# A change to a kernel

A Trainium2 kernel in raw Bass. Each change is traced through the code before it is run; then its result is given, and at the end why.

## The inputs

From the reference program:

~~~python
kernel_name = 'mk_perceiver_d4_seqx_r4_c803b6'
~~~

The reference program's inputs, by name, type and shape:

~~~text
x: float32 [2, 256, 256]
ctx_1024: float32 [2, 4096, 256]
L0_xattn_Wk: float32 [256, 256]
L0_xattn_Wv: float32 [256, 256]
L0_xattn_bv: float32 [256]
L0_xattn_Wq: float32 [256, 256]
L0_xattn_bq: float32 [256]
L0_xattn_Wo: float32 [256, 256]
L0_xattn_bo: float32 [256]
L0_attn_Wq: float32 [256, 256]
L0_attn_bq: float32 [256]
L0_attn_Wk: float32 [256, 256]
L0_attn_bk: float32 [256]
L0_attn_Wv: float32 [256, 256]
L0_attn_bv: float32 [256]
L0_attn_dist_emb: float32 [1023, 16]
L0_ffn_w_router: float32 [256, 8]
L0_ffn_w_up: float32 [7, 256, 1024]
L0_ffn_w_gate: float32 [7, 256, 1024]
L0_ffn_w_down: float32 [7, 1024, 256]
L0_ffn_ws_up: float32 [256, 1024]
L0_ffn_ws_gate: float32 [256, 1024]
L0_ffn_ws_down: float32 [1024, 256]
L1_xattn_ln_m_g: float32 [256]
L1_xattn_ln_m_b: float32 [256]
L1_xattn_ln_l_g: float32 [256]
L1_xattn_ln_l_b: float32 [256]
L1_xattn_Wq: float32 [256, 1024]
L1_xattn_Wkv: float32 [256, 2048]
L1_xattn_Wout: float32 [1024, 256]
L1_attn_Wq: float32 [256, 256]
L1_attn_Wk: float32 [256, 256]
L1_attn_Wv: float32 [256, 256]
L1_attn_Wo: float32 [256, 256]
L1_attn_Wbet: float32 [256, 16]
L1_attn_Wf: float32 [256, 16]
L1_attn_norm_w: float32 [256]
L1_ffn_Wg: float32 [256, 8]
L1_ffn_bg: float32 [8]
L1_ffn_W1: float32 [8, 256, 1024]
L1_ffn_b1: float32 [8, 1024]
L1_ffn_W2: float32 [8, 1024, 256]
L1_ffn_b2: float32 [8, 256]
L2_xattn_Wq: float32 [256, 256]
L2_xattn_bq: float32 [256]
L2_xattn_Wk: float32 [256, 256]
L2_xattn_bk: float32 [256]
L2_xattn_Wv: float32 [256, 256]
L2_xattn_bv: float32 [256]
L2_xattn_Wo: float32 [256, 256]
L2_xattn_bo: float32 [256]
L2_attn_ln1_g: float32 [256]
L2_attn_ln1_b: float32 [256]
L2_attn_Wqkv: float32 [256, 768]
L2_attn_bqkv: float32 [768]
L2_attn_Wo: float32 [256, 256]
L2_attn_bo: float32 [256]
L2_attn_ln2_g: float32 [256]
L2_attn_ln2_b: float32 [256]
L2_attn_W1: float32 [256, 1024]
L2_attn_b1: float32 [1024]
L2_attn_W2: float32 [1024, 256]
L2_attn_b2: float32 [256]
L2_ffn_expert_embeddings: float32 [8, 256]
L2_ffn_first_linear: float32 [8, 512, 256]
L2_ffn_second_linear: float32 [8, 256, 512]
L3_xattn_Wq: float32 [256, 256]
L3_xattn_bq: float32 [256]
L3_xattn_Wk: float32 [256, 256]
L3_xattn_bk: float32 [256]
L3_xattn_Wv: float32 [256, 256]
L3_xattn_bv: float32 [256]
L3_xattn_Wo: float32 [256, 256]
L3_xattn_bo: float32 [256]
L3_attn_W_in: float32 [1024, 256]
L3_attn_conv_w: float32 [512, 4]
L3_attn_conv_b: float32 [512]
L3_attn_W_x: float32 [96, 512]
L3_attn_W_dt: float32 [512, 64]
L3_attn_b_dt: float32 [512]
L3_attn_A_log: float32 [512, 16]
L3_attn_D_param: float32 [512]
L3_attn_W_out: float32 [256, 512]
L3_ffn_gate_w: float32 [16, 256]
L3_ffn_ws_in: float32 [256, 256]
L3_ffn_vs_in: float32 [256, 256]
L3_ffn_ws_out: float32 [256, 256]
L3_ffn_e_win: float32 [16, 256, 128]
L3_ffn_e_vin: float32 [16, 256, 128]
L3_ffn_e_wout: float32 [16, 128, 256]
~~~

## The kernel

This version passes the check below. Parts that the changes do not touch are left out, as marked.

~~~python
import itertools
from contextlib import ExitStack, contextmanager
import numpy as np
import concourse.bass as bass
from concourse import mybir
ALU = mybir.AluOpType
ACT = mybir.ActivationFunctionType
F32 = mybir.dt.float32
BF16 = mybir.dt.bfloat16
U32 = mybir.dt.uint32
AX = mybir.AxisListType.X
P = 128
B = 2
S = 256
# ... lines 15 to 57 left out
    def sb(self, name, shape, dt=F32):
        return self.held.enter_context(self.nc.sbuf_tensor(name, shape, dt))
# ... lines 60 to 63 left out
def keep_busy(nc, k, room, n):
    for _ in range(n):
        nc.tensor.matmul(room, k.ident[:, :], k.ident[:, :], start=True, stop=True, skip_group_check=True)
# ... lines 67 to 202 left out
def project_residual(nc, k, srcT, w, name, chunks=KC, bias=None, held=None):
    with Tensors(nc) as t, stage(nc, name + "_load", name + "_mm", name + "_sum") as (block, load, mm, summed):
# ... lines 205 to 223 left out
        def _(dve):
            if bias is not None:
                dve.wait_ge(here, loads)
                for i in range(TT):
                    last = nc.vector.tensor_tensor(k.X[:, i, :], k.X[:, i, :], br[:, :], ALU.add)
# ... lines 229 to 233 left out
def context_attention_one_head(nc, k, d):
    KT = CTX // P
    STEPS = KT // 2
# ... lines 237 to 241 left out
    with Tensors(nc) as t:
# ... lines 243 to 315 left out
        with Tensors(nc) as u, stage(nc, *["l0_" + n for n in names]) as (block, *sems):
# ... lines 317 to 323 left out
            pr = u.sb("l0_pr", [P, 2, 2, S])
# ... lines 325 to 370 left out
            def _(pe):
# ... lines 372 to 385 left out
                def scores(b, s):
# ... lines 387 to 398 left out
                    for qt in range(QT if s < 2 else 0):
                        nc.tensor.matmul(pss[:, a % 2, :, qt * P:(qt + 1) * P], k.onesb[:, :],
                                         dg[:, b, qt, :].unsqueeze(1).broadcast_to([P, 2, P]), start=(qt == 0), stop=False,
                                         skip_group_check=True)
# ... lines 403 to 532 left out
        with Tensors(nc) as u, stage(nc, "l0_o_turned", "l0_o_copied", "l0_o_mm", "l0_o_sum", "l0_o_vo_mm", "l0_o_vo") as (
# ... lines 534 to 556 left out
            def _(act):
                act.wait_ge(vo_mm, 1)
                nc.scalar.copy(wvo[:, :, :], pvo[:, 0, :, :]).then_inc(vo_copied, 1)
                for c in range(KC):
                    act.wait_ge(turned, c + 1)
                    nc.scalar.copy(OT[:, c, :], flip[:, c, :]).then_inc(copied, 1)
            @block.vector
            def _(dve):
                dve.wait_ge(vo_mm, 1)
                nc.vector.tensor_tensor(bvo[:, :], pvo[:, 1, 0, :], bo[:, :], ALU.add).then_inc(summed, 1)
                dve.wait_ge(summed, 1)
                nc.vector.tensor_tensor(k.X[:, :, :], k.X[:, :, :], bvo[:, :].unsqueeze(1).broadcast_to([P, TT, D]), ALU.add).then_inc(summed, 1)
                dve.wait_ge(summed, 2)
# ... lines 570 to 572 left out
def linear_T(nc, k, srcT, dstT, w, name, bias=None, out_chunks=KC, in_chunks=KC):
    with Tensors(nc) as t, stage(nc, name + "_load", name + "_mm", name + "_ev") as (block, load, mm, ev):
# ... lines 575 to 594 left out
        def _(act):
            act.wait_ge(load, loads)
            for m in range(out_chunks):
# ... lines 598 to 600 left out
                else:
                    nc.scalar.copy(dstT[:, m, :], ps[:, m % 2, :]).then_inc(ev, 1)
# ... lines 603 to 635 left out
def context_share(nc, k, d, cx, first, last, sems):
# ... lines 637 to 644 left out
    class Share:
# ... lines 646 to 681 left out
        def products(pe, weights=()):
# ... lines 683 to 707 left out
            def subtract(n, part):
                q, m = divmod(n, KC)
                pe.wait_ge((read1, read2)[part], n + 1)
                nc.tensor.matmul(cx.psk[:, n % 4, :], k.less[:, :], cx.kst[:, q % SRING, m, part, :], start=False, stop=True,
                                 skip_group_check=True).then_inc((part1, part2)[part], 1)
# ... lines 713 to 745 left out
def narrow_attention(nc, k, d, pre, KPd, Vd, OT):
    hd, UH, NU, VW, RING = HD16, 4, 4, HD16 + 1, 4
    STEPS = CTX // P
    SCALE = float(hd) ** -0.5
    UNITS = B * NU
# ... lines 751 to 762 left out
    with Tensors(nc) as u, stage(nc, *[pre + "_" + n for n in names]) as (block, *sems):
        (w_here, wv_here, q_mm, q_act, part1, part2, sel_mm, sel_in, masked, masked_more, scratch_out, qs_in, kh_in0, kh_in1, ks_in0, ks_in1, v_in0, v_in1, cleared,
         ones_rows, ones_in, c_here0, c_here1, c_here2, c_here3, v_mm, v_ev, v_out0, v_out1, v_out2, turn, turn_read, wide, wide_read, peak, scored, exps, averaged, o_copied, chain) = sems
# ... lines 766 to 784 left out
        pr = u.sb(pre + "_pr", [P, RING, UH, S])
# ... lines 786 to 800 left out
        def _(sp):
            def stack(n, which=range(3)):
                b, c, half = where(n)
# ... lines 804 to 811 left out
            def leading(n):
                b, c, half = where(n)
                for x in range(2):
                    sp.dma_start(KH[64 * x:64 * x + 64, n % 2, :], KPd[b, c][0][64 * half:64 * half + 64]).then_inc(kh_in[n % 2], 16)
# ... lines 816 to 864 left out
        def _(pe):
# ... lines 866 to 965 left out
            for m in range(KC):
                for c in range(KC):
                    i = nc.tensor.matmul(pss[:, m, :], w[:, c, m * P:(m + 1) * P], k.NT[:, c, :], start=(c == 0), stop=(c == KC - 1),
                                         skip_group_check=True)
                i.then_inc(q_mm, 1)
            for part in range(2):
                for m in range(KC):
                    pe.wait_ge(q_act, KC * part + m + 1)
                    nc.tensor.matmul(pss[:, m, :], k.less[:, :], qp[:, part, m, :], start=False, stop=True,
                                     skip_group_check=True).then_inc((part1, part2)[part], 1)
# ... lines 976 to 1016 left out
        def _(act):
# ... lines 1018 to 1022 left out
            for i in range(3, 2 * NU, 2):
                act.wait_ge(sel_mm, i + 1)
                nc.scalar.copy(QM[:, i // 2, 1, :], pss[:, 3, :]).then_inc(masked_more, 1)
# ... lines 1026 to 1040 left out
        def _(dve):
            links, taken = [0], [0]
            def link(i):
                links[0] += 1
                i.then_inc(chain, 1)
                dve.wait_ge(chain, links[0])
# ... lines 1047 to 1138 left out
def latent_attention(nc, k, d, pre, OT):
    hd, RING, GROUPS = HD64, 6, B * 4
    UNITS = KC * GROUPS
    KT = (CTX + S) // P
    STEPS = KT // 2
# ... lines 1144 to 1153 left out
    with Tensors(nc) as u_, stage(nc, *[pre + "_" + n for n in names]) as (block, *sems):
        (c_here0, c_here1, c_here2, c_here3, c_here4, c_here5, c_here6, c_here7, w_here, q_mm, q_ev, k_mm, k_ev, v_mm, v_ev, k_cast, peaks, peak_read, diag, rows, row_in,
         seeded, scored, exps, averaged, o_copied, sum_dve, sum_pool, den, den_read, o_done, chain) = sems
# ... lines 1157 to 1170 left out
        pr = u_.sb(pre + "_pr", [P, RING, 2, 2, S])
# ... lines 1172 to 1198 left out
        def averages_in(r):
            steps = range(max(0, 4 * r - 2), 4 * r + 2)
            u = ends_in(r)
            last = 4 * r - 1 if not filled(r) else STEPS * (u + 1) - 1 if u is not None and STEPS * (u + 1) - 1 <= 4 * r else -1
# ... lines 1203 to 1265 left out
        def _(pe):
# ... lines 1267 to 1302 left out
            def peak_products(z, qt):
                g, pieces = of_slot(z)
                for x, (m, j) in enumerate(pieces):
                    n = 512 // len(pieces)
                    for h in range(2):
                        half = slice(64 * h, 64 * h + 64)
# ... lines 1309 to 1314 left out
            def scores(a):
# ... lines 1316 to 1318 left out
                for e in range(2):
                    kt = 2 * s + e
                    for h in range(2):
                        half = slice(64 * h, 64 * h + 64)
                        keys = K[half, m, kt * P:(kt + 1) * P] if kt < CTX // P else KL[half, g % 2, m, e * P:(e + 1) * P]
                        i = nc.tensor.matmul(pss[:, 2 * (a % 2) + h, e * S:(e + 1) * S], keys, Q[half, g % 2, m, :], start=False, stop=True,
                                             skip_group_check=True)
# ... lines 1326 to 1338 left out
            def denominators(u):
                pe.wait_ge(sum_dve, STEPS * (u + 1))
# ... lines 1341 to 1433 left out
        def _(act):
            def evict_keys(z):
# ... lines 1436 to 1439 left out
                nc.scalar.copy(into, psm[:, key_bank(z), :]).then_inc(k_ev, 1)
            def evict_values(v):
                act.wait_ge(v_mm, v + 1)
                nc.scalar.copy(V[:, v % VRING, :, :, :].rearrange("p t h e -> p (t h e)"), psm[:, 2, :]).then_inc(v_ev, 1)
            def take_rows(u, bank):
                act.wait_ge(rows, u + 1)
                nc.scalar.copy(neg[:, u % 2, :, :].rearrange("p h q -> p (h q)"), psm[:, bank, :]).then_inc(row_in, 1)
# ... lines 1447 to 1453 left out
            def exponentials(a):
                act.wait_ge(scored, a + 1)
                if a >= RING:
                    act.wait_ge(averaged, a - RING + 1)
                    act.wait_ge(sum_dve, a - RING + 1)
# ... lines 1459 to 1462 left out
            def take_denominators(u):
# ... lines 1464 to 1466 left out
                nc.scalar.copy(rec[:, :], psm[:, 2, 0:S]).then_inc(den_read, 1)
# ... lines 1468 to 1504 left out
        def _(dve):
            links = [0]
            def link(i):
                links[0] += 1
                i.then_inc(chain, 1)
                dve.wait_ge(chain, links[0])
# ... lines 1511 to 1537 left out
            def sum_step(a):
# ... lines 1539 to 1545 left out
                else:
                    dve.wait_ge(sum_dve, a)
                    i = nc.vector.tensor_tensor(acc[:, n, 0, :, :], acc[:, n, 0, :, :], pr[:, a % RING, :, 0, :], ALU.add)
                i.then_inc(sum_dve, 1)
# ... lines 1550 to 1605 left out
def experts(nc, k, pieces, name, n_experts, chunks, body, kind, weights, b1=None):
# ... lines 1607 to 1610 left out
    STEPS = body * chunks
    NR = 2
    with nc.Fori(0, n_experts // body) as it, Tensors(nc) as t:
        with stage(nc, *[name + f"_load{i}" for i in range(PIECES)], name + "_w", name + "_in", name + "_act", name + "_hid",
# ... lines 1615 to 1624 left out
            def w_in(s, part, c):
                p, half = divmod(s, 2)
                o = (part * KC + c) * 2 * P + half * P
                return wt[:, p, o:o + P]
            def w_out(s):
                p, half = divmod(s, 2)
# ... lines 1631 to 1709 left out
def route(nc, k, d, name, E, kind, W, capacity=0, pos=None, loaded=None, held=None):
    K2 = kind in ("capacity_slots", "capacity_tokens")
    with Tensors(nc) as t, stage(nc, name + "_load", name + "_mm", name + "_chain", name + "_act", name + "_shifted", name + "_choices") as (
# ... lines 1713 to 1759 left out
        def _(dve):
            links = [0]
            def link(i):
                links[0] += 1
                i.then_inc(chain, 1)
                dve.wait_ge(chain, links[0])
# ... lines 1766 to 1837 left out
def layer0_ff(nc, k, d):
    E, CH, MT, RING = 8, 8, 10, 3
# ... lines 1840 to 1845 left out
    with Tensors(nc) as t:
# ... lines 1847 to 1873 left out
        with stage(nc, *[name + "_" + n for n in names]) as (block, *sems):
            (routed, ranked, chain, shifted, exped, choices, slots, tiles, x_in0, x_in1, turned, turn_ev, t_here0, t_here1, t_here2, s_mm, s_act, s_hid,
             s_down, s_added, t_mm, t_act, t_hid, t_down, y_ev, y_out) = sems
            moved, back = k.moved, k.back
# ... lines 1878 to 1906 left out
            py = t.ps(name + "_py", [P, 2, 512])
            pr = t.ps(name + "_pr", [P, 512])
# ... lines 1909 to 1936 left out
            def _(pool):
# ... lines 1938 to 1942 left out
                for i in range(TT):
                    pool.indirect_dma_start(Z[:, i, :], None, ys, bass.IndirectOffsetOnAxis(of_slot[:, i:i + 1], 0)).then_inc(back, 16)
# ... lines 1945 to 2020 left out
            def _(act):
# ... lines 2022 to 2026 left out
                def turned_out(j):
                    act.wait_ge(turned, j + 1)
                    nc.scalar.copy(XT[:, :, j * P:(j + 1) * P], (pt, pr)[j % 2][:, 0:KC * P].rearrange("p (c s) -> p c s", c=KC)).then_inc(turn_ev, 1)
# ... lines 2030 to 2044 left out
            def _(dve):
                links = [0]
                def link(i):
                    links[0] += 1
                    i.then_inc(chain, 1)
                    dve.wait_ge(chain, links[0])
# ... lines 2051 to 2093 left out
                for i in range(TT):
                    dve.wait_ge(s_down, i + 1)
                    nc.vector.tensor_tensor(k.X[:, i, :], py[:, i % 2, 0:D], k.X[:, i, :], ALU.add).then_inc(s_added, 1)
                dve.wait_ge(s_added, TT)
                for q in range(2 * MT):
                    j, half = divmod(q, 2)
# ... lines 2100 to 2104 left out
                    if half == 0 and j >= 1:
                        dve.wait_ge(t_down, j)
                        nc.vector.tensor_copy(Y[:, j - 1, :], py[:, (j - 1) % 2, 0:D]).then_inc(y_ev, 1)
                dve.wait_ge(t_down, MT)
                nc.vector.tensor_copy(Y[:, MT - 1, :], py[:, (MT - 1) % 2, 0:D]).then_inc(y_ev, 1)
                dve.wait_ge(back, 16 * TT)
# ... lines 2111 to 2126 left out
def layer1_ff(nc, k, d):
    E, CH, CAP = 8, 8, -(-12 * T * 2 // 80)
    CW, TAIL = 160, 32
    RING, PER = 6, CH // 2
    PW = 2 * (KC * P + D)
    GROUPS = ((0, 3), (3, 6), (6, 8))
    KT = E + 2
    name = "f1e"
    with Tensors(nc) as t:
# ... lines 2136 to 2157 left out
        with stage(nc, *[name + "_" + n for n in names]) as (block, *sems):
# ... lines 2159 to 2165 left out
            py = t.ps(name + "_py", [P, 2, 512])
# ... lines 2167 to 2282 left out
            def _(act):
                def copy_gathered(n):
                    e0, e1 = GROUPS[n]
                    act.wait_ge(gath, KC * n + 1)
                    nc.scalar.copy(XT[:, 0, e0 * CAP:e1 * CAP], po[:, KC * n % 4, 0:(e1 - e0) * CAP]).then_inc(gath_act, 1)
                def copy_turned(kt):
                    act.wait_ge(turned, kt + 1)
                    nc.scalar.copy(GT[:, kt, :], po[:, kt % 4, :]).then_inc(turn_ev, 1)
# ... lines 2291 to 2293 left out
                for e in range(E):
                    if e >= 4:
                        act.wait_ge(tail_mm, e // 4)
                    for ch in range(CH):
                        s = e * CH + ch
                        act.wait_ge(up_mm, s + 1)
                        nc.scalar.activation(hT[:, e % 4, ch, :], pin[:, s % 2, 0:CAP], ACT.Gelu_apprx_tanh, bias=bt[:, s:s + 1]).then_inc(gelu, 1)
# ... lines 2301 to 2307 left out
            def _(dve):
                def add_y(kt):
                    e = kt if kt < 4 else kt - 1
                    dve.wait_ge(down_mm, e + 1)
                    nc.vector.tensor_copy(Y[:, e, :], py[:, 0, 0:D]).then_inc(y_ev, 1)
# ... lines 2313 to 2335 left out
def layer2_ff(nc, k, d):
# ... lines 2337 to 2339 left out
    with Tensors(nc) as t:
# ... lines 2341 to 2359 left out
        with stage(nc, *[name + "_" + n for n in names]) as (block, *sems):
# ... lines 2361 to 2368 left out
            py = t.ps(name + "_py", [P, 2, 512])
# ... lines 2370 to 2438 left out
            def _(act):
                act.wait_ge(gath, 1)
                nc.scalar.copy(XT[:, 0, :], po[:, 0, :]).then_inc(gath_act, 1)
                for e in range(E):
                    act.wait_ge(up_mm, e + 1)
                    nc.scalar.activation(hT[:, e, :, :].rearrange("p c s -> p (c s)"), pin[:, e % 2, 0:CH * CAP], ACT.Relu).then_inc(hid, 1)
                    if e == 3:
                        for kt in range(KT):
                            act.wait_ge(turned, kt + 1)
                            nc.scalar.copy(GT[:, kt, :], po[:, kt, :]).then_inc(turn_ev, 1)
            @block.vector
            def _(dve):
# ... lines 2451 to 2455 left out
                for q in range(KT):
                    dve.wait_ge(down_mm, q + 1)
                    nc.vector.tensor_copy(Y[:, q, :], py[:, q % 2, 0:D]).then_inc(y_ev, 1)
# ... lines 2459 to 2567 left out
def self_attention(nc, k, d, pre, held, qT, kT, V, O, relative):
# ... lines 2569 to 2579 left out
    with Tensors(nc) as u:
        names = "masked scaled_keys rel_dve rel_act rel out0 out1 out2 out3 add0 add1 add2 add3 add4 add5 add6 add7 scored summed peak expd turned pT_done av evicted flipped chain scaled added".split()
        with stage(nc, *[pre + "_" + n for n in names]) as (block, *sems):
            (masked, scaled_keys, rel_dve, rel_act, rel, out0, out1, out2, out3, add0, add1, add2, add3, add4, add5, add6, add7, scored, summed, peak, expd, turned,
             pT_done, av, evicted, flipped, chain, scaled, added) = sems
# ... lines 2585 to 2588 left out
            pr = u.sb(pre + "_pr", [P, 2, QT, S])
# ... lines 2590 to 2610 left out
            def _(sp):
# ... lines 2612 to 2616 left out
                def shifted(n):
                    sp.wait_ge(outs[n % 4], 16 * (n // 4 + 1))
                    if n >= AR:
                        sp.wait_ge(summed, n - AR + 1)
# ... lines 2621 to 2649 left out
            def _(pe):
                def turn(n):
# ... lines 2652 to 2654 left out
                    for kt in range(QT):
                        for qt in range(QT):
                            m = nc.tensor.transpose(pst[:, n % 2, kt, qt, :], pr[:, n % 2, qt, kt * P:(kt + 1) * P], k.ident[:, :])
                    m.then_inc(turned, 1)
                def average(a):
# ... lines 2660 to 2662 left out
                    for kt in range(QT):
                        for r in range(2):
# ... lines 2665 to 2667 left out
                            m = nc.tensor.matmul(pso[x:x + 32, 0, 0:S], V[:, b * QT + kt, h * hd:h * hd + 32],
                                                 pT[:, r, kt, :, :].rearrange("p t q -> p (t q)"),
                                                 start=(kt == 0), stop=(kt == QT - 1), skip_group_check=True)
                    m.then_inc(av, 1)
                def flip(f):
                    pe.wait_ge(evicted, f + 1)
                    if f >= 1:
                        pe.wait_ge(scaled, QT * f)
                    for qt in range(QT):
                        m = nc.tensor.transpose(pso[:, 1, qt * P:(qt + 1) * P], avs[:, qt * P:(qt + 1) * P], k.ident[:, :])
                    m.then_inc(flipped, 1)
                def products(p, x):
# ... lines 2680 to 2682 left out
                    if 0 < p < LAG or p == 0 and x:
                        keep_busy(nc, k, pst[:, 0, 0, 0, :], 2)
# ... lines 2685 to 2687 left out
                    for r in range(2):
                        part = slice(64 * r, 64 * r + 64)
                        nc.tensor.matmul(psr[:, r, 0:RW], (qz, kz)[side][part, (2 * p + r) % MR, i * P:(i + 1) * P],
                                         emb[part, side, P * (1 - i):P * (1 - i) + RW], start=True, stop=True).then_inc(rel, 1)
                def added_terms(p):
                    for r in range(2):
                        n = 2 * p + r
                        pe.wait_ge(adds[n % AR], 16 * (n // AR + 1))
                        if n >= 2:
                            pe.wait_ge(summed, n - 1)
                        for qt in range(QT):
                            for kt in range(QT):
                                nc.tensor.matmul(pss[:, r, qt, kt * P:(kt + 1) * P], add[:, n % AR, 2 + kt, qt * P:(qt + 1) * P],
                                                 k.ident[:, :], is_transpose=True, start=(qt == 0 and kt == 0), stop=False, skip_group_check=True)
                def scores(p):
# ... lines 2703 to 2706 left out
                    else:
                        pe.wait_ge(masked, 2 * (p + 1))
                        if p >= 1:
                            pe.wait_ge(summed, 2 * p)
                    for qt in range(QT):
                        for r in range(2):
                            part = slice(64 * r, 64 * r + 64)
                            m = nc.tensor.matmul(pss[:, r, qt, :], qz[part, (2 * p + r) % MR, qt * P:(qt + 1) * P], keys[part, c, b * S:(b + 1) * S],
                                                 start=(qt == 0 and not relative), stop=True, skip_group_check=True)
                    m.then_inc(scored, 1)
                keep_busy(nc, k, pst[:, 0, 0, 0, :], 14 if relative else 6)
                if relative:
                    pe.wait_ge(load, 32)
                for p in range(PAIRS + LAG + 3):
# ... lines 2721 to 2725 left out
                    if relative and s == PAIRS - LAG:
                        pe.wait_ge(rel_act, 4 * PAIRS)
                        pe.wait_ge(rel_dve, 4 * PAIRS)
                        keep_busy(nc, k, psr[:, 0, 0:P], 10)
# ... lines 2730 to 2745 left out
                keep_busy(nc, k, psr[:, 0, 0:P], 8)
            @block.vector
            def _(dve):
                links = [0]
                def link(i):
                    links[0] += 1
                    i.then_inc(chain, 1)
                    dve.wait_ge(chain, links[0])
# ... lines 2754 to 2759 left out
                def total(n):
# ... lines 2761 to 2765 left out
                    nc.vector.tensor_tensor(sc[:, n % 4, :, :], pss[:, n % 2, :, :], add[:, n % AR, 0:QT, :] if relative else held.table[:, :, :], ALU.add).then_inc(summed, 1)
                    dve.wait_ge(summed, n + 1)
                    link(nc.vector.reduce_max(mx[:, n, :], sc[:, n % 4, :, :], AX))
                    nc.vector.tensor_scalar(nm[:, n, :], mx[:, n, :], -SC, None, ALU.mult).then_inc(peak, 1)
                def normalize(f):
# ... lines 2771 to 2774 left out
                    for qt in range(QT):
# ... lines 2776 to 2778 left out
                        if relative:
                            if f or qt:
                                dve.wait_ge(added, QT * f + qt)
                            nc.vector.tensor_tensor(quad[:, :, :, :], part, each, ALU.mult).then_inc(scaled, 1)
                            dve.wait_ge(scaled, QT * f + qt + 1)
                            nc.vector.tensor_tensor(o, o, quad[:, :, :, :], ALU.add).then_inc(added, 1)
                        else:
                            nc.vector.tensor_tensor(o, part, each, ALU.mult).then_inc(scaled, 1)
# ... lines 2787 to 2800 left out
            def _(act):
                def copy_row(p, x):
# ... lines 2803 to 2806 left out
                    nc.scalar.copy(rows[:, n % 4, x, :], psr[:, 0, 0:RW]).then_inc(rel_act, 1)
                def exponentials(n):
# ... lines 2809 to 2811 left out
                    for qt in range(QT):
                        nc.scalar.activation(pr[:, n % 2, qt, :], sc[:, n % 4, qt, :], ACT.Exp, bias=nm[:, n, qt:qt + 1], scale=SC,
                                             accum_out=sums[:, n, qt:qt + 1]).then_inc(expd, 1)
                def copy_turned(n):
# ... lines 2816 to 2818 left out
                    nc.scalar.copy(pT[:, n % 2, :, :, :], pst[:, n % 2, :, :, :]).then_inc(pT_done, 1)
                for p in range(PAIRS + LAG + 3):
# ... lines 2821 to 2837 left out
                    if 0 <= a < PAIRS and a % 2:
# ... lines 2839 to 2841 left out
                        nc.scalar.copy(avs[:, :], pso[:, 0, 0:S]).then_inc(evicted, 1)
# ... lines 2843 to 2867 left out
def rotate(nc, k, held, both, name):
    with Tensors(nc) as t, stage(nc, name + "_mm", name + "_a", name + "_b") as (block, mm, ca, cb):
# ... lines 2870 to 2874 left out
        def _(pe):
# ... lines 2876 to 2879 left out
            keep_busy(nc, k, spare[:, :], 16)
# ... lines 2881 to 2974 left out
def delta_blocks(nc, k, d, heads, gates, packed, own, cx, last):
    NB = GROUP // C8
    NG = S // GROUP
    with Tensors(nc) as t, stage(nc, "b_load", "b_zero", "b_chain", "b_prod", "b_used", "b_done", "b_out", *["bn_" + n for n in cx.SEMS]) as (
            block, load, zeroed, chain, prod, used, done, stored, *shared):
        share = context_share(nc, k, d, cx, 0, last, shared)
# ... lines 2981 to 2986 left out
        X = t.sb("b_X", [P, NB, C8, 2 * HD16])
# ... lines 2988 to 2994 left out
        WQ = slice(HD16, 2 * HD16)
        WA = slice(2 * HD16, 2 * HD16 + C8)
        WK = slice(2 * HD16 + C8, 3 * HD16 + C8)
# ... lines 2998 to 3019 left out
        def _(pool):
            nc.gpsimd.memset(H[:, :, :, :], 0.0).then_inc(zeroed, 1)
            pool.wait_ge(load, 64)
            for s in range(C8):
                nc.gpsimd.tensor_tensor(qp[:, s, :, s:C8, :], Q[:, :, s:C8, :],
                                        K[:, :, s, :].unsqueeze(2).broadcast_to([P, NB, C8 - s, HD16]), ALU.mult).then_inc(prod, 1)
        @block.scalar
        def _(act):
            for n in range(share.turns):
                if n == share.turns // 2:
                    act.wait_ge(zeroed, 3)
                    nc.scalar.copy(pk[:, :, C8, 0:HD16], E[:, :, C8 - 1, 0].unsqueeze(2).broadcast_to([P, NB, HD16])).then_inc(done, 1)
                share.reads(act, n)
        @block.vector
        def _(dve):
            links = [0]
            def link(i):
                links[0] += 1
                i.then_inc(chain, 1)
                dve.wait_ge(chain, links[0])
# ... lines 3040 to 3072 left out
            for s in range(C8):
                dve.wait_ge(prod, s + 1)
# ... lines 3075 to 3077 left out
def delta_chunks(nc, k, d, packed, own, oA, cx, first, last):
    NB, NG, PB = S // C8, S // GROUP, GROUP // C8
    WQA = slice(HD16, 2 * HD16 + C8)
    HALF = (HD16 + C8) // 2
    WK = slice(2 * HD16 + C8, 3 * HD16 + C8)
    UR, FEW = 8, 2
    with Tensors(nc) as t, stage(nc, "e_load", "e_load0", "e_load1", "e_load2", "e_load3", "e_zero", "e_chain", "e_own", "e_update", "e_state", "e_half", "e_prod", "e_out",
                                    *["en_" + n for n in cx.SEMS]) as (
            block, first_load, load0, load1, load2, load3, zero, chain, own_in, update, state, half, prod, out, *shared):
        load = (load0, load1, load2, load3)
        share = context_share(nc, k, d, cx, first, last, shared)
# ... lines 3089 to 3093 left out
        def tokens(c):
            return slice(c * C8, (c + 1) * C8)
# ... lines 3096 to 3100 left out
        def _(sp):
            def rows_of(first, last, here):
                span = slice(first * C8, last * C8)
                W = (last - first) * (C8 + 1)
                sp.dma_start(rows[:, first:last, :, :].rearrange("p c t e -> p (c t e)"),
                             packed[:, :, first * (C8 + 1):last * (C8 + 1), :].rearrange("b h s e -> (b h) (s e)").unsqueeze(1).broadcast_to([B * NH, VH, W * ROW])).then_inc(here, 16)
# ... lines 3107 to 3128 left out
        def _(act):
            def own_values(c):
# ... lines 3131 to 3133 left out
                nc.scalar.copy(pu[:, c % UR, :, 0:C8, HD16], u0[:, tokens(c), :].rearrange("p t v -> p v t")).then_inc(own_in, 1)
# ... lines 3135 to 3146 left out
        def _(dve):
            def outputs(c):
                dve.wait_ge(prod, c + 1)
                nc.vector.reduce_sum(oA[:, tokens(c), :], po[:, c % 3, :, :, 0:HALF], AX).then_inc(out, 1)
            nc.vector.memset(state_of(0), 0.0).then_inc(zero, 1)
            dve.wait_ge(zero, 1)
            for c in range(NB):
# ... lines 3154 to 3156 left out
                nc.vector.tensor_tensor(pu[:, c % UR, :, 0:C8 + 1, 0:HD16], rows[:, c, :, 0:HD16].unsqueeze(1).broadcast_to([P, VL, C8 + 1, HD16]),
                                        state_of(c).unsqueeze(2).broadcast_to([P, VL, C8 + 1, HD16]), ALU.mult).then_inc(chain, 1)
                if c >= 2:
                    outputs(c - 2)
                dve.wait_ge(chain, 2 * c + 1)
# ... lines 3162 to 3164 left out
                nc.vector.tensor_tensor(pu[:, c % UR, :, C8 + 1:2 * C8 + 1, 0:HD16], rows[:, c, 0:C8, WK].unsqueeze(1).broadcast_to([P, VL, C8, HD16]),
                                        updates_of(c).unsqueeze(3).broadcast_to([P, VL, C8, HD16]), ALU.mult).then_inc(chain, 1)
                dve.wait_ge(chain, 2 * c + 2)
# ... lines 3168 to 3171 left out
        def _(pool):
            for c in range(NB):
# ... lines 3174 to 3176 left out
                nc.gpsimd.tensor_tensor(po[:, c % 3, :, :, :], rows[:, c, 0:C8, WQA].unsqueeze(2).broadcast_to([P, C8, VL, HD16 + C8]),
                                        hist[:, c, :, :].unsqueeze(1).broadcast_to([P, C8, VL, HD16 + C8]), ALU.mult).then_inc(half, 1)
                pool.wait_ge(half, c + 1)
                nc.gpsimd.tensor_tensor(po[:, c % 3, :, :, 0:HALF], po[:, c % 3, :, :, 0:HALF], po[:, c % 3, :, :, HALF:2 * HALF],
                                        ALU.add).then_inc(prod, 1)
def layer1_self(nc, k, d):
    heads = nc.dram_tensor("delta_heads", (3, B, NH, S, HD16), F32, kind="Internal").ap()
    gates = nc.dram_tensor("delta_gates", (2, B, NH, S), F32, kind="Internal").ap()
    with Tensors(nc) as t:
# ... lines 3186 to 3280 left out
        with Tensors(nc) as u, stage(nc, "g_turned", "g_copied", "g_chain", "g_root") as (block, turned, copied, chain, root):
# ... lines 3282 to 3286 left out
            def _(pe):
                for i in range(QT):
                    for x in range(VL):
                        m = nc.tensor.transpose(ps[:, i, x, :], oA[:, i * P:(i + 1) * P, x], k.ident[:, :])
                    m.then_inc(turned, 1)
                keep_busy(nc, k, spare[:, :], 20)
            @block.vector
            def _(dve):
                links = [0]
                def link(i):
                    links[0] += 1
                    i.then_inc(chain, 1)
                    dve.wait_ge(chain, links[0])
# ... lines 3300 to 3321 left out
def layer3_self(nc, k, d):
    DI, NS, R, KW = 512, 16, 64, 4
    DC = DI // P
    XD = R + 2 * NS
    QB = T // P
    with Tensors(nc) as t:
# ... lines 3328 to 3333 left out
        w = t.sb("m_win", [P, KC, 2 * DI])
        wx = t.sb("n_wx", [P, DC, XD])
        wdt = t.sb("n_wdt", [R, DI])
        wo = projection_ahead(t, "mp", d, "m_wout", chunks=DC)
        cr = t.sb("m_cr", [P, NS, T])
        Bt = t.sb("m_Bt", [P, QB, NS])
# ... lines 3340 to 3348 left out
        with Tensors(nc) as u, stage(nc, "m_mm", "m_ev", "m_zero", "m_conv", "m_xc_done") as (block, mm, ev, zero, conv, xc_done):
# ... lines 3350 to 3359 left out
            def _(pe):
# ... lines 3361 to 3367 left out
                keep_busy(nc, k, spare[:, :], 18)
            @block.scalar
            def _(act):
                for m in range(2 * DC):
                    act.wait_ge(mm, m + 1)
                    if m < DC:
                        nc.scalar.copy(xp[:, m, :, KW - 1:KW - 1 + S], ps[:, m % 2, :].rearrange("p (b s) -> p b s", b=B)).then_inc(ev, 1)
# ... lines 3375 to 3381 left out
            def _(dve):
                nc.vector.memset(xp[:, :, :, 0:KW - 1], 0.0).then_inc(zero, 1)
                dve.wait_ge(zero, 1)
# ... lines 3385 to 3398 left out
        with Tensors(nc) as u, stage(nc, "n_mm", "n_ev", "n_dmm", "n_pre", "n_exp", "n_chain", "n_turned", "n_c_out") as (
                block, mm, ev, dmm, pre, expd, chain, turned, c_out):
# ... lines 3401 to 3406 left out
            pt = u.ps("n_pt", [P, QB, P])
# ... lines 3408 to 3417 left out
            def _(pe):
# ... lines 3419 to 3425 left out
                for x in range(QB):
                    m = nc.tensor.transpose(pt[:, x, 0:XD], dbl[:, x * P:(x + 1) * P], k.ident[0:XD, 0:XD])
                m.then_inc(turned, 1)
                pe.wait_ge(expd, 3)
                keep_busy(nc, k, spare[:, :], 24)
            @block.scalar
            def _(act):
                act.wait_ge(mm, 1)
                nc.scalar.copy(dbl[:, :], px[:, :]).then_inc(ev, 1)
                act.wait_ge(turned, 1)
                nc.scalar.copy(Bt[:, :, :], pt[:, :, R:R + NS])
                act.wait_ge(pre, 2)
                nc.scalar.activation(e[:, :, :], e[:, :, :], ACT.Exp, scale=-1.0).then_inc(expd, 1)
                act.wait_ge(pre, 3)
                nc.scalar.activation(ln[:, :, :], w1[:, :, :], ACT.Ln).then_inc(expd, 1)
                act.wait_ge(expd, 2)
                nc.scalar.activation(inv[:, :, :], ln[:, :, :], ACT.Exp, scale=-1.0).then_inc(expd, 1)
            @block.vector
            def _(dve):
                links = [0]
                def link(i):
                    links[0] += 1
                    i.then_inc(chain, 1)
                    dve.wait_ge(chain, links[0])
                for c in range(DC):
                    dve.wait_ge(dmm, c + 1)
                    i = nc.vector.tensor_scalar(dt[:, c, :], pd[:, c, :], par[:, c, 1:2], None, ALU.add)
                link(i)
                nc.vector.scalar_tensor_tensor(e[:, :, :], dt[:, :, :], -1.0, dt[:, :, :], ALU.mult, ALU.max).then_inc(pre, 1)
                dve.wait_ge(pre, 1)
                nc.vector.tensor_scalar(dt[:, :, :], dt[:, :, :], 0.0, None, ALU.max).then_inc(pre, 1)
                dve.wait_ge(expd, 1)
                nc.vector.tensor_scalar(w1[:, :, :], e[:, :, :], 1.0, None, ALU.add).then_inc(pre, 1)
                dve.wait_ge(pre, 3)
                link(nc.vector.scalar_tensor_tensor(e[:, :, :], w1[:, :, :], 1.0, e[:, :, :], ALU.subtract, ALU.subtract))
                dve.wait_ge(expd, 2)
                link(nc.vector.tensor_tensor(dt[:, :, :], dt[:, :, :], ln[:, :, :], ALU.add))
                dve.wait_ge(expd, 3)
                link(nc.vector.tensor_tensor(e[:, :, :], e[:, :, :], inv[:, :, :], ALU.mult))
                link(nc.vector.tensor_tensor(dt[:, :, :], dt[:, :, :], e[:, :, :], ALU.subtract))
# ... lines 3466 to 3473 stand in the diff
            weighed = u.sb("o_weighed", [P, 2, QB, DI])
# ... lines 3475 to 3480 stand in the diff
                x = 2 * (i % 2)
                return ring[:, i // 2 % 2, x:x + 2, :]
            def weigh(eng, i):
                return eng.tensor_tensor(of(pr, i), of(h, i), cr[:, i // 2, :].unsqueeze(1).broadcast_to([P, 2, T]), ALU.mult)
            @block.tensor
            def _(pe):
                for c in range(DC):
                    pe.wait_ge(dx_done, c + 1)
                    for x in range(QB):
                        m = nc.tensor.transpose(py[:, c, x * P:(x + 1) * P], dx[:, c, x * P:(x + 1) * P], k.ident[:, :])
                    m.then_inc(turned, 1)
                for i in range(UNITS + 3):
                    if i < UNITS:
                        n, hf = divmod(i, 2)
                        pe.wait_ge(scaled, n + 1)
                        if i >= 2:
                            pe.wait_ge(scan, i - 1)
                        for c in range(2):
                            for x in range(QB):
                                ch = (2 * hf + c) * P
                                m = nc.tensor.transpose(pb[:, hf, c, x * P:(x + 1) * P], weighed[:, n % 2, x, ch:ch + P], k.ident[:, :])
                        m.then_inc(bu_done, 1)
                    if i >= 3:
                        j = i - 3
                        if j < UNITS - 1:
                            pe.wait_ge(prod, j + 1)
# ... lines 3507 to 3515 stand in the diff
                    n, hf = divmod(i, 2)
                    if i >= 4:
                        act.wait_ge(scan, i - 3)
                    for c in range(2):
                        o = of(ab, i)[:, c, :].rearrange("p (b s) -> p b s", b=B)[:, :, 1:S]
                        by = dt[:, 2 * hf + c, :].rearrange("p (b s) -> p b s", b=B)[:, :, 1:S]
                        m = nc.scalar.activation(o, by, ACT.Exp, scale=A[:, 2 * hf + c, n:n + 1])
                    m.then_inc(abar, 1)
                act.wait_ge(zero, 1)
                for hf in range(2):
                    decays(hf)
                    act.wait_ge(turned, 2 * hf + 2)
                    nc.scalar.copy(dxT[:, 2 * hf + 1, :, :], py[:, 2 * hf + 1, :].rearrange("p (x q) -> p x q", x=QB)).then_inc(copied_act, 1)
                act.wait_ge(copied_dve, 2)
                act.wait_ge(copied_act, 2)
                for n in range(NS):
                    if n >= 2:
                        act.wait_ge(bu_done, 2 * (n - 1))
                    for x in range(QB):
                        m = nc.scalar.activation(weighed[:, n % 2, x, :].rearrange("p (c q) -> p c q", c=DC), dxT[:, :, x, :], ACT.Copy, scale=Bt[:, x, n:n + 1])
                    m.then_inc(scaled, 1)
# ... lines 3537 to 3542 stand in the diff
                    if i % (2 * CN) == 0:
                        pool.wait_ge(c_here[i // (2 * CN)], 16)
                    pool.wait_ge(scan, i + 1)
                    if i >= 4:
                        pool.wait_ge(summed, i - 3)
                    weigh(nc.gpsimd, i).then_inc(prod, 1)
            @block.vector
            def _(dve):
                nc.vector.memset(ab[:, :, :, :].rearrange("p r c (b s) -> p (r c b) s", b=B)[:, :, 0:1], 0.0).then_inc(zero, 1)
                for c in range(DC):
                    nc.vector.tensor_tensor(dx[:, c, :], dt[:, c, :], xc[:, c, :], ALU.mult).then_inc(dx_done, 1)
                for hf in range(2):
                    dve.wait_ge(turned, 2 * hf + 1)
                    nc.vector.tensor_copy(dxT[:, 2 * hf, :, :], py[:, 2 * hf, :].rearrange("p (x q) -> p x q", x=QB)).then_inc(copied_dve, 1)
                for c in range(DC):
                    nc.vector.tensor_scalar(y[:, c, :], xc[:, c, :], par[:, c, 2:3], None, ALU.mult).then_inc(skip, 1)
                for i in range(UNITS):
                    dve.wait_ge(abar, i + 1)
                    dve.wait_ge(bu_done, i + 1)
                    if i >= 4:
                        dve.wait_ge(prod, i - 3)
                    flat = "p c s -> p (c s)"
                    nc.vector.tensor_tensor_scan(of(h, i).rearrange(flat), of(ab, i).rearrange(flat), pb[:, i % 2, :, :].rearrange(flat),
                                                 0.0, ALU.mult, ALU.add).then_inc(scan, 1)
                dve.wait_ge(scan, UNITS)
# ... lines 3568 to 3578 stand in the diff
def scan_layouts(a, i, rows, cols, spread):
    n = "L1_attn_"
    a["d_w3"] = np.ascontiguousarray(np.stack([rows(i[n + w]) for w in ("Wq", "Wk", "Wv")], 1))
    a["d_wg"] = rows(np.concatenate([i[n + "Wf"], i[n + "Wbet"]], 1))
    a["d_norm_w"] = spread(i[n + "norm_w"])
    a["d_wo"] = rows(i[n + "Wo"])
    two = np.ones((P, 1), np.float32)
    two[NH:2 * NH] = 2
    a["twos"] = two
    n = "L3_attn_"
    a["m_win"] = rows(i[n + "W_in"].T)
    def lane(v):
        return np.ascontiguousarray(v.reshape(4, P, -1).transpose(1, 0, 2))
    a["m_par"] = np.concatenate([lane(i[n + "conv_b"]), lane(i[n + "b_dt"]), lane(i[n + "D_param"]), lane(i[n + "conv_w"])], 2)
    a["m_A_log"] = lane(i[n + "A_log"])
    a["m_wx"], a["m_wdt"], a["m_wout"] = rows(i[n + "W_x"].T), np.ascontiguousarray(i[n + "W_dt"].T), rows(i[n + "W_out"].T)
class Kernel:
    pass
def program(nc, d, out):
    k = Kernel()
    NUMBERS["now"] = Numbers(nc)
    with Tensors(nc) as t:
        k.moved, k.back = t.sem("rows_moved"), t.sem("rows_back")
        k.X = t.sb("X", [P, TT, D])
        k.N = t.sb("N", [P, TT, D])
        k.NT = t.sb("NT", [P, KC, T])
        k.ident = t.sb("ident", [P, P])
        k.onesb = t.sb("ones_bf16", [P, P], BF16)
# ... lines 3607 to 3610 left out
        with stage(nc, "x_load", "unused") as (block, load, _unused):
            @block.sync
            def _(sp):
                sp.dma_start(k.X[:, :, :], d["x"]).then_inc(load, 16)
                sp.dma_start(k.ident[:, :], d["ident"]).then_inc(load, 16)
# ... lines 3616 to 3623 left out
            def _(dve):
                dve.wait_ge(load, 64)
                nc.vector.tensor_scalar(k.less[:, :], k.ident[:, :], -1.0, None, ALU.mult)
# ... lines 3627 to 3636 left out
def layouts(inp):
# ... lines 3638 to 3649 left out
    a["ident"] = np.eye(P, dtype=np.float32)
# ... lines 3651 to 3668 left out
~~~

## The check

Each version is built for the chip and then run in the instruction-level simulator with its race detector on. The run must end, and the outputs must be finite and agree with the reference within bounds. A version can fail by a data race, a semaphore race, a deadlock, NaN or inf, wrong values, a read of memory that it has not written, or a refusal by the build. The simulator fills memory that was never written with NaN and refuses most reads of bytes that still belong to an earlier tile.

## Change 1, to the kernel above

~~~diff
--- before.py
+++ after.py
@@ -3466,8 +3466,8 @@
                 nc.vector.tensor_scalar(A[:, :, :], A[:, :, :], -1.0, None, ALU.mult)
         y = t.sb("m_y", [P, DC, T])
         with Tensors(nc) as u, stage(nc, "o_zero", "o_dx", "o_turned", "o_copied_dve", "o_copied_act", "o_scaled", "o_abar", "o_bu", "o_scan", "o_prod",
-                                     "o_last", "o_sum", "o_skip", "o_chain") as (
-                block, zero, dx_done, turned, copied_dve, copied_act, scaled, abar, bu_done, scan, prod, last, summed, skip, chain):
+                                     "o_last", "o_sum", "o_sum_dve", "o_sum_act", "o_back", "o_skip", "o_chain") as (
+                block, zero, dx_done, turned, copied_dve, copied_act, scaled, abar, bu_done, scan, prod, last, summed, sum_dve, sum_act, back, skip, chain):
             UNITS = 2 * NS
             dx = u.sb("o_dxs", [P, DC, T])
             dxT = u.sb("o_dxT", [P, DC, QB, P])
@@ -3475,6 +3475,7 @@
             ab = u.sb("o_ab", [P, 2, DC, T])
             h = u.sb("o_h", [P, 2, DC, T])
             pr = u.sb("o_pr", [P, 2, DC, T])
+            yT = u.sb("o_yT", [P, QB, DI])
             pb = u.ps("o_pb", [P, 2, 2, T])
             py = u.ps("o_py", [P, DC, T])
             def of(ring, i):
@@ -3507,9 +3508,19 @@
                         else:
                             pe.wait_ge(last, 1)
                         for c in range(2):
-                            m = nc.tensor.matmul(py[:, 2 * (j % 2) + c, :], k.ident[:, :], of(pr, j)[:, c, :], start=(j < 2), stop=(j >= UNITS - 2))
+                            ch = (2 * (j % 2) + c) * P
+                            for x in range(QB):
+                                m = nc.tensor.matmul(py[:, x, ch:ch + P], of(pr, j)[:, c, x * P:(x + 1) * P], k.ident[:, :],
+                                                     is_transpose=True, start=(j == 0 and c == 0), stop=(j >= UNITS - 2), skip_group_check=True)
                         m.then_inc(summed, 1)
-                keep_busy(nc, k, pb[:, 0, 0, 0:P], 16)
+                for hf in range(2):
+                    pe.wait_ge(sum_dve, hf + 1)
+                    pe.wait_ge(sum_act, hf + 1)
+                    for c in range(2):
+                        for x in range(QB):
+                            m = nc.tensor.transpose(pb[:, hf, c, x * P:(x + 1) * P], yT[:, x, (2 * hf + c) * P:(2 * hf + c + 1) * P], k.ident[:, :])
+                    m.then_inc(back, 1)
+                keep_busy(nc, k, py[:, 0, 0:P], 16)
             @block.scalar
             def _(act):
                 def decays(i):
@@ -3537,6 +3548,10 @@
                     if n + 1 < NS:
                         decays(2 * n + 2)
                         decays(2 * n + 3)
+                act.wait_ge(summed, UNITS)
+                for hf in range(2):
+                    half = slice(2 * hf * P, 2 * (hf + 1) * P)
+                    nc.scalar.copy(yT[:, 2:4, half], py[:, 2:4, half]).then_inc(sum_act, 1)
             @block.gpsimd
             def _(pool):
                 for i in range(UNITS - 1):
@@ -3568,11 +3583,15 @@
                 dve.wait_ge(summed, UNITS - 4)
                 dve.wait_ge(c_here[3], 16)
                 weigh(nc.vector, UNITS - 1).then_inc(last, 1)
+                dve.wait_ge(summed, UNITS)
+                for hf in range(2):
+                    half = slice(2 * hf * P, 2 * (hf + 1) * P)
+                    nc.vector.tensor_copy(yT[:, 0:2, half], py[:, 0:2, half]).then_inc(sum_dve, 1)
                 dve.wait_ge(skip, DC)
                 for hf in range(2):
                     part = slice(2 * hf, 2 * hf + 2)
-                    dve.wait_ge(summed, UNITS - 1 + hf)
-                    nc.vector.tensor_tensor(y[:, part, :], py[:, part, :], y[:, part, :], ALU.add).then_inc(chain, 1)
+                    dve.wait_ge(back, hf + 1)
+                    nc.vector.tensor_tensor(y[:, part, :], pb[:, hf, :, :], y[:, part, :], ALU.add).then_inc(chain, 1)
                     dve.wait_ge(chain, hf + 1)
                     nc.vector.tensor_tensor(y[:, part, :], y[:, part, :], zs[:, part, :], ALU.mult)
         project_residual(nc, k, y, None, "mp", chunks=DC, held=wo)
~~~

### Trace

1. The diff in order, with T = B*S = 512, QB = 4, DC = 4, DI = 512, NS = 16 and UNITS = 32.
   - Stage names: adds `o_sum_dve`, `o_sum_act`, `o_back`, unpacked as `sum_dve, sum_act, back`.
   - SBUF: adds `yT` [P, 4, 512] F32, 8 KiB per partition.
   - PE accumulation: the target changes from `py[:, 2*(j%2)+c, :]` to `py[:, x, ch:ch+P]`. The instruction changes to `is_transpose=True` with the product as `lhsT`, and `start` becomes `(j == 0 and c == 0)`.
   - PE tail: waits on `sum_dve` and `sum_act`, transposes `yT` into `pb[:, hf, c, ...]`, and increments `back`. `keep_busy` moves from `pb` to `py[:, 0, 0:P]`.
   - ACT tail: waits `summed` 32, then makes two copies of `py[:, 2:4, half]` into `yT[:, 2:4, half]`.
   - DVE tail: waits `summed` 32, makes two copies of `py[:, 0:2, half]`, then reads `pb[:, hf]` after `back` instead of `py` after `summed`.

2. Names. The string list has zero, dx, turned, copied_dve, copied_act, scaled, abar, bu, scan, prod, last, sum, sum_dve, sum_act, back, skip, chain: 17. The tuple after `block` also has 17 in the same order. The local `back` is separate from `k.back`, and the new strings carry the `o_` prefix. The unpacking is sound.

3. Banks. `pb` [P,2,2,512] F32 is 4 x 2 KiB = 4 banks and `py` [P,4,512] is 4 banks, 8 in all, with no new PSUM tensor. `py[:, x, ch:ch+P]` has x up to 3 and ch up to (2*1+1)*128 = 384, ending at 512. Each write stays in bank x.

4. Meaning of the new accumulation. `of(pr, j)[:, c, x*P:(x+1)*P]` is [128 channels, 128 tokens]; lhsT.T @ identity gives [tokens, channels]. For j = 0, c = 0, 1 goes to columns 0 and 128. For j = 1 the columns are 256 and 384. For j = 31, j%2 = 1, again 256 and 384. Channel block 2*hf+c matches `of`, which picks x = 2*(i%2). The layout holds.

5. Flags by hand, bank x = 0. At j = 0, c = 0 `start` is True: the bank's bits are cleared and columns 0:128 are overwritten and set. At j = 0, c = 1 `start` is False with clear bits on 128:256: overwrite. At j = 1 columns 256:384 and 384:512 also find clear bits and overwrite. At j = 2, c = 0 the bits on 0:128 are set: add. No later `start` of the accumulation loop falls in the bank, since c = 0 of j = 0 is the only one there and it comes first in the loop for every x. Old `dx` data left in the bank is overwritten in all 512 columns, so none survives into the sum.

6. Does a transpose add at all? The Trainium skill's PSUM page says that a PE transpose of 1- or 2-byte elements never accumulates and always overwrites. Here `pr`, `k.ident` and `py` are treated as F32 (`k.ident = t.sb("ident", [P, P])` defaults to F32; `pr` is allocated through `u.sb("o_pr", [P, 2, DC, T])`, also F32). The same page says an fp32 transpose did set the bit on its outputs and places the no-add rule on narrow elements only. That supports adding but does not state it outright. The printed `added_terms` uses the same form with `start=False`, yet only on distinct columns, followed by plain matmuls that add. So a transpose adding onto a transpose is new here. If it overwrote instead, the last state's product alone would remain and values would be wrong. The rule as worded points to accumulation, with residual doubt.

7. First write against earlier readers of `py`. Formerly j = 0 touched banks 0 and 1; now it touches all four. Bank 0 and 2 readers are the DVE `dxT` copies (`copied_dve`), bank 1 and 3 readers are ACT (`copied_act`). j = 0 waits `prod` 1; Pool waited `scan` 1; that scan waited `bu_done` 1; PE waited `scaled` 1; ACT issued it after `act.wait_ge(copied_dve, 2)` and `act.wait_ge(copied_act, 2)`. All four bank reads complete before the first new write.

8. The `pr` ring. `summed` still rises once per j on the last instruction, after all eight transposes of that slot. At i = 4 Pool waits `summed` 1, at i = 30 it waits 27; DVE's own unit 31 waits `summed` 28. MATMULs complete in program order, so one increment covers the eight. Reuse of a slot stays ordered.

9. End of the loop. PE i = 34 handles j = 31 behind `pe.wait_ge(last, 1)`, given by DVE before its new wait. `summed` reaches 32, releasing ACT and DVE. PE then waits `sum_dve` 1 and `sum_act` 1, which both engines raise without needing `back`. DVE waits `back` 1 only after both its copies. ACT needs nothing more. There is no cycle.

10. Concurrent reads in the tail. DVE takes `py` banks 0 and 1, ACT takes banks 2 and 3, while PE writes only `pb` in its new loop. Does a shared bank exist between ACT and DVE when their halves differ? The x range separates them at every hf, so none.

11. `yT` coverage. Half 0 is columns 0:256, half 1 is 256:512. DVE fills x = 0, 1 and ACT x = 2, 3. For hf = 0 PE reads all x, columns 0:256, after both counts are 1; meanwhile the engines write 256:512. For hf = 1 both counts are 2. Every byte read was written, and the completion increments sit on the copies themselves.

12. `pb` overwritten while the scan still reads? The last scans read `pb[:, 0]` and `pb[:, 1]`. DVE has `dve.wait_ge(scan, UNITS)` before its copies, so `sum_dve` 1 follows scan 32. PE's wait on it orders the write after the reads. The transposes of one bank use separate columns and each overwrites, so cleared bits do no harm.

13. Final adds. `back` 1 covers banks of `pb[:, 0]`; DVE reads them while PE may write `pb[:, 1]`, other banks. `back` 2 frees the second pair. Shapes are [P,2,512] on all three operands, with only one PSUM input. Back-transposed data is [channels, tokens] at x*128, the layout `y` uses. `skip` and `chain` waits are kept.

14. `keep_busy` on `py[:, 0, 0:P]` writes bank 0 after PE has passed `sum_dve` 2, when DVE's two reads of bank 0 are done. ACT never reads bank 0, and the final adds no longer read `py`. The removed `summed` waits of 31 and 32 are replaced by `summed` 32 plus `back`.

15. Space. Printed large tensors: `cr` 32 KiB, `ab`, `h`, `pr`, `weighed` 16 each, `dx`, `dxT`, `y` and `yT` 8 each. The remaining allocations are partly left out, so no total forms; with D at 256, which the one-bank rows suggest, a rough count lies near 180 of about 208 KiB. No overflow is shown.

16. Weighing. Ordering, coverage, layout and shapes all close. The riskiest new access is the repeated fp32 transpose into `py[:, x, ch:ch+P]`: its flags close through `start=(j == 0 and c == 0)`, and its order behind the old readers through `act.wait_ge(copied_dve, 2)` with `act.wait_ge(copied_act, 2)`. What remains is whether fp32 transposes add, which would fail as wrong values if they did not. The forecast is a pass.

Verdict before the run: it passes the check (chance of passing: 79 in 100).

### Result

The version passed the check. It also gave the right result on a Trainium2 chip.

## Why change 1 passed

A near version failed with a data race:

~~~text
PsumBankConflict: PSUM bank conflict (core 0): DVE READ(o_pb) and the earlier PE WRITE(o_pb) both use PSUM bank 0, partitions 0-31, and nothing orders them: the earlier instruction is PE instruction #13235 and engine DVE is only synchronized with PE instructions through #13221.
Prior Instruction I-36322 :  PE Matmult out=[dt.float32@o_pb_set:[[2048, 128], [1, 128]]] in=[dt.float32@ident_set:[[128, 128], [1, 128]], dt.float32@ident_set:[[128, 128], [1, 128]]] start_tensor_calc=True stop_tensor_calc=True tile_size=(128, 128) tile_position=(0, 0) 
[cut]
~~~

From that version to this one:

~~~diff
--- before.py
+++ after.py
@@ -3521,5 +3521,5 @@
                             m = nc.tensor.transpose(pb[:, hf, c, x * P:(x + 1) * P], yT[:, x, (2 * hf + c) * P:(2 * hf + c + 1) * P], k.ident[:, :])
                     m.then_inc(back, 1)
-                keep_busy(nc, k, pb[:, 0, 0, 0:P], 16)
+                keep_busy(nc, k, py[:, 0, 0:P], 16)
             @block.scalar
             def _(act):
~~~

The easiest place to break is the warm-up at the end of the PE queue. After this change the closing DVE adds read `pb[:, hf, :, :]`, held only by `dve.wait_ge(back, hf + 1)`. `back` is raised by the last transpose of each half, so it says nothing about PE work issued later.

The near version kept `keep_busy(nc, k, pb[:, 0, 0, 0:P], 16)` after those transposes. Its message names a PE Matmult with `ident` as both inputs, writing o_pb bank 0, and a DVE READ(o_pb) that nothing orders after it. DVE was synchronized with PE only through #13221, while the write was #13235. The read is likely the hf = 0 add, the closing add that touches bank 0.

Here `keep_busy(nc, k, py[:, 0, 0:P], 16)` writes py bank 0 instead. Before it PE has passed `pe.wait_ge(sum_dve, hf + 1)` at hf = 1, so both DVE copies out of `py[:, 0:2, half]` are complete. ACT's last reads are of `py[:, 2:4, half]`, and no closing add reads `py`. The rule comes from the message and from the PSUM page of the Trainium skill: two engines on one bank and quadrant must be ordered. In the old kernel warm-up in `pb` was safe because the closing adds read `py`, and the scans had finished with `pb`.

The trace in hindsight. The forecast was right. Step 14 decided it: it placed the warm-up in py bank 0 behind `sum_dve` 2 and noted that the final adds no longer read `py`. Step 12 closed the other side, the last scans' reads of `pb`, and step 13 the closing adds against the other half's transposes. Step 6 left open whether an fp32 transpose adds onto an earlier transpose; the simulator's pass settles that for the checker, and the separate right result on the chip supports it there for this kernel. Step 15 rested on left-out allocations and a guess at D; the build accepted the space.

To carry over. When a change makes a last reader use a different PSUM tensor, check any trailing warm-up matmuls against that reader: a semaphore raised before them does not order them.
